# First hand-synchronised version of the DLRM top tower: embedding gather, transposes, packed Gram matmuls, pair repacking and a three-layer MLP

A Trainium2 kernel in raw Bass, reviewed for correctness before it was run.

## The reference

~~~python
import numpy as np
import jax
import jax.numpy as jnp
def _softmax(x, axis=-1):
    return jax.nn.softmax(x, axis=axis)
def _gelu(x):
    return jax.nn.gelu(x, approximate=True)
def _silu(x):
    return jax.nn.silu(x)
def _sigmoid(x):
    return jax.nn.sigmoid(x)
def _layernorm(x, axis=-1, eps=1e-05):
    m = jnp.mean(x, axis=axis, keepdims=True)
    v = jnp.var(x, axis=axis, keepdims=True)
    return (x - m) / jnp.sqrt(v + eps)
def _scatter_add(tgt, idx, src, axis=0):
    return tgt.at[idx].add(src)
def _segment_sum(src, seg, n):
    return jax.ops.segment_sum(src, seg, n)
kernel_name = 'mk_dlrm_tower_d1_rec_r8_d43d44'
def setup_inputs(seed: int=0):
    np.random.seed(seed)
    _w = jnp.asarray
    def _rec_inputs():
        import jax
        import jax.numpy as jnp
        _tk = jax.random.key(seed)
        ids = jnp.stack([jax.random.randint(jax.random.fold_in(_tk, 200 + f), (512,), 0, v, jnp.int32) for f, v in enumerate([12500, 125000, 1000, 1250, 12500, 12500, 1000, 1000, 1000, 1250, 1250, 12500, 12500, 1000, 12500, 1250, 12500, 12500, 12500, 1000, 1000, 1000, 1000, 1000, 1000, 1000])], axis=1)
        tbl_0 = 0.05 * jax.random.normal(jax.random.fold_in(_tk, 500 + 0), (12500, 128), jnp.float32)
        tbl_1 = 0.05 * jax.random.normal(jax.random.fold_in(_tk, 500 + 1), (125000, 128), jnp.float32)
        tbl_2 = 0.05 * jax.random.normal(jax.random.fold_in(_tk, 500 + 2), (1000, 128), jnp.float32)
        tbl_3 = 0.05 * jax.random.normal(jax.random.fold_in(_tk, 500 + 3), (1250, 128), jnp.float32)
        tbl_4 = 0.05 * jax.random.normal(jax.random.fold_in(_tk, 500 + 4), (12500, 128), jnp.float32)
        tbl_5 = 0.05 * jax.random.normal(jax.random.fold_in(_tk, 500 + 5), (12500, 128), jnp.float32)
        tbl_6 = 0.05 * jax.random.normal(jax.random.fold_in(_tk, 500 + 6), (1000, 128), jnp.float32)
        tbl_7 = 0.05 * jax.random.normal(jax.random.fold_in(_tk, 500 + 7), (1000, 128), jnp.float32)
        tbl_8 = 0.05 * jax.random.normal(jax.random.fold_in(_tk, 500 + 8), (1000, 128), jnp.float32)
        tbl_9 = 0.05 * jax.random.normal(jax.random.fold_in(_tk, 500 + 9), (1250, 128), jnp.float32)
        tbl_10 = 0.05 * jax.random.normal(jax.random.fold_in(_tk, 500 + 10), (1250, 128), jnp.float32)
        tbl_11 = 0.05 * jax.random.normal(jax.random.fold_in(_tk, 500 + 11), (12500, 128), jnp.float32)
        tbl_12 = 0.05 * jax.random.normal(jax.random.fold_in(_tk, 500 + 12), (12500, 128), jnp.float32)
        tbl_13 = 0.05 * jax.random.normal(jax.random.fold_in(_tk, 500 + 13), (1000, 128), jnp.float32)
        tbl_14 = 0.05 * jax.random.normal(jax.random.fold_in(_tk, 500 + 14), (12500, 128), jnp.float32)
        tbl_15 = 0.05 * jax.random.normal(jax.random.fold_in(_tk, 500 + 15), (1250, 128), jnp.float32)
        tbl_16 = 0.05 * jax.random.normal(jax.random.fold_in(_tk, 500 + 16), (12500, 128), jnp.float32)
        tbl_17 = 0.05 * jax.random.normal(jax.random.fold_in(_tk, 500 + 17), (12500, 128), jnp.float32)
        tbl_18 = 0.05 * jax.random.normal(jax.random.fold_in(_tk, 500 + 18), (12500, 128), jnp.float32)
        tbl_19 = 0.05 * jax.random.normal(jax.random.fold_in(_tk, 500 + 19), (1000, 128), jnp.float32)
        tbl_20 = 0.05 * jax.random.normal(jax.random.fold_in(_tk, 500 + 20), (1000, 128), jnp.float32)
        tbl_21 = 0.05 * jax.random.normal(jax.random.fold_in(_tk, 500 + 21), (1000, 128), jnp.float32)
        tbl_22 = 0.05 * jax.random.normal(jax.random.fold_in(_tk, 500 + 22), (1000, 128), jnp.float32)
        tbl_23 = 0.05 * jax.random.normal(jax.random.fold_in(_tk, 500 + 23), (1000, 128), jnp.float32)
        tbl_24 = 0.05 * jax.random.normal(jax.random.fold_in(_tk, 500 + 24), (1000, 128), jnp.float32)
        tbl_25 = 0.05 * jax.random.normal(jax.random.fold_in(_tk, 500 + 25), (1000, 128), jnp.float32)
        _rk = jax.random.fold_in(_tk, 7)
        r_bottom_output = -0.000520686 + 1.00062 * jax.random.normal(jax.random.fold_in(_rk, 101), (512, 128), jnp.float32)
        W_top1 = 0.0456912 * jax.random.normal(jax.random.fold_in(_tk, 801), (479, 512), jnp.float32)
        W_top2 = 0.0441942 * jax.random.normal(jax.random.fold_in(_tk, 802), (512, 256), jnp.float32)
        W_top3 = 0.0625 * jax.random.normal(jax.random.fold_in(_tk, 803), (256, 1), jnp.float32)
        b_top1 = jnp.zeros((512,), jnp.float32)
        b_top2 = jnp.zeros((256,), jnp.float32)
        return (r_bottom_output, ids, tbl_0, tbl_1, tbl_2, tbl_3, tbl_4, tbl_5, tbl_6, tbl_7, tbl_8, tbl_9, tbl_10, tbl_11, tbl_12, tbl_13, tbl_14, tbl_15, tbl_16, tbl_17, tbl_18, tbl_19, tbl_20, tbl_21, tbl_22, tbl_23, tbl_24, tbl_25, W_top1, b_top1, W_top2, b_top2, W_top3)
    r_bottom_output, ids, tbl_0, tbl_1, tbl_2, tbl_3, tbl_4, tbl_5, tbl_6, tbl_7, tbl_8, tbl_9, tbl_10, tbl_11, tbl_12, tbl_13, tbl_14, tbl_15, tbl_16, tbl_17, tbl_18, tbl_19, tbl_20, tbl_21, tbl_22, tbl_23, tbl_24, tbl_25, W_top1, b_top1, W_top2, b_top2, W_top3 = _rec_inputs()
    def _L0_rec_setup():
        import jax, jax.numpy as jnp
        import numpy as np
        NUM_FEATURES = 27
        _TRIU_I, _TRIU_J = np.triu_indices(NUM_FEATURES, k=1)
        key = jax.random.key(seed)
        k1, k2 = jax.random.split(key)
        bottom_output = jax.random.normal(k1, (2048, 128), dtype=jnp.float32)
        embeddings = jax.random.normal(k2, (2048, 26, 128), dtype=jnp.float32)
        return {'bottom_output': bottom_output, 'embeddings': embeddings}
    _L0_rec_all = _L0_rec_setup()
    _L0_rec_in = {k: v for k, v in _L0_rec_all.items() if k in ()}
    del _L0_rec_all
    return {'r_bottom_output': r_bottom_output, 'ids': ids, 'tbl_0': tbl_0, 'tbl_1': tbl_1, 'tbl_2': tbl_2, 'tbl_3': tbl_3, 'tbl_4': tbl_4, 'tbl_5': tbl_5, 'tbl_6': tbl_6, 'tbl_7': tbl_7, 'tbl_8': tbl_8, 'tbl_9': tbl_9, 'tbl_10': tbl_10, 'tbl_11': tbl_11, 'tbl_12': tbl_12, 'tbl_13': tbl_13, 'tbl_14': tbl_14, 'tbl_15': tbl_15, 'tbl_16': tbl_16, 'tbl_17': tbl_17, 'tbl_18': tbl_18, 'tbl_19': tbl_19, 'tbl_20': tbl_20, 'tbl_21': tbl_21, 'tbl_22': tbl_22, 'tbl_23': tbl_23, 'tbl_24': tbl_24, 'tbl_25': tbl_25, 'W_top1': W_top1, 'b_top1': b_top1, 'W_top2': W_top2, 'b_top2': b_top2, 'W_top3': W_top3}
def reference(r_bottom_output, ids, tbl_0, tbl_1, tbl_2, tbl_3, tbl_4, tbl_5, tbl_6, tbl_7, tbl_8, tbl_9, tbl_10, tbl_11, tbl_12, tbl_13, tbl_14, tbl_15, tbl_16, tbl_17, tbl_18, tbl_19, tbl_20, tbl_21, tbl_22, tbl_23, tbl_24, tbl_25, W_top1, b_top1, W_top2, b_top2, W_top3):
    import jax
    import jax.numpy as jnp
    def _L0_rec_ref(bottom_output, embeddings):
        import jax, jax.numpy as jnp
        import numpy as np
        NUM_FEATURES = 27
        _TRIU_I, _TRIU_J = np.triu_indices(NUM_FEATURES, k=1)
        all_emb = jnp.concatenate([bottom_output[:, None, :], embeddings], axis=1)
        gram = jnp.einsum('bfd,bgd->bfg', all_emb, all_emb)
        return gram[:, _TRIU_I, _TRIU_J]
    e = jnp.stack([tbl_0[ids[:, 0]], tbl_1[ids[:, 1]], tbl_2[ids[:, 2]], tbl_3[ids[:, 3]], tbl_4[ids[:, 4]], tbl_5[ids[:, 5]], tbl_6[ids[:, 6]], tbl_7[ids[:, 7]], tbl_8[ids[:, 8]], tbl_9[ids[:, 9]], tbl_10[ids[:, 10]], tbl_11[ids[:, 11]], tbl_12[ids[:, 12]], tbl_13[ids[:, 13]], tbl_14[ids[:, 14]], tbl_15[ids[:, 15]], tbl_16[ids[:, 16]], tbl_17[ids[:, 17]], tbl_18[ids[:, 18]], tbl_19[ids[:, 19]], tbl_20[ids[:, 20]], tbl_21[ids[:, 21]], tbl_22[ids[:, 22]], tbl_23[ids[:, 23]], tbl_24[ids[:, 24]], tbl_25[ids[:, 25]]], axis=1)
    z = _L0_rec_ref(r_bottom_output, e)
    z = z.reshape(z.shape[0], -1)
    h = jnp.concatenate([z, r_bottom_output], axis=1)
    h = jnp.maximum(h @ W_top1 + b_top1, 0.0)
    h = jnp.maximum(h @ W_top2 + b_top2, 0.0)
    y = h @ W_top3
    return y
_drawn_inputs = setup_inputs
def setup_inputs(seed=0):
    import zlib
    import numpy as np
    out = dict(_drawn_inputs(seed))
    spreads = {'b_top1': (0.0, 0.1), 'b_top2': (0.0, 0.1)}
    factors = {}
    for name, (base, spread) in spreads.items():
        noise = np.random.default_rng([zlib.crc32(name.encode()), seed]).standard_normal(out[name].shape)
        drawn = base * np.exp(spread * noise) if base else spread * noise
        out[name] = jnp.asarray(drawn.astype(out[name].dtype))
    for name, factor in factors.items():
        out[name] = (out[name] * factor).astype(out[name].dtype)
    return out
~~~

## The kernel

A first version; none has passed the check yet.

The kernel gathers 26 embedding rows per sample with indirect DMAs and transposes all 27 features on TensorE into a 32-slot layout. It then forms the pairwise dot products four samples at a time. The Vector and Scalar engines move the diagonal blocks of each packed Gram product into a partition layout that matches a host-permuted W_top1, so the triangle selection becomes zero rows in the weights. Three matmul layers follow, with ReLU and bias on ScalarE. Explicit semaphores pipeline the MLP of one 128-sample tile behind the transposes of the next.

~~~python
from contextlib import ExitStack
import concourse.bass as bass
from concourse import mybir
F32 = mybir.dt.float32
I32 = mybir.dt.int32
ALU = mybir.AluOpType
ACT = mybir.ActivationFunctionType
P = 128
B = 512
D = 128
NTAB = 26
NF = NTAB + 1
TILES = B // P
SLOT = 32
QUADS = (NF + 3) // 4
PACK = P // SLOT
HALF = 64
NMM = HALF // PACK
PAIR_COLS = NF - 1
KG = (PAIR_COLS + 3) // 4
H1, H2 = 512, 256
N1, N2 = H1 // P, H2 // P
def quad_slots(q):
    return range(4 * q, min(4 * q + 4, NF))
def build(nc, bottom, ids, tables, w1_pairs, w1_bottom, b1, w2, b2, w3, out):
    ctx = ExitStack()
    with ctx:
        def sb(name, shape, dt=F32):
            return ctx.enter_context(nc.sbuf_tensor(name, shape, dt))
        def ps(name, shape, dt=F32):
            return ctx.enter_context(nc.psum_tensor(name, shape, dt))
        def sem(name):
            return ctx.enter_context(nc.semaphore(name))
        idx = sb("idx", [P, TILES, NTAB], I32)
        emb = sb("emb", [P, TILES, NF, D])
        embT = sb("embT", [P, B, SLOT])
        pairs = sb("pairs", [P, KG, B])
        w1p = sb("w1p", [P, KG, H1])
        w1b = sb("w1b", [P, H1])
        w2s = sb("w2s", [P, N1, H2])
        w3s = sb("w3s", [P, N2])
        b1s = sb("b1s", [P, N1])
        b2s = sb("b2s", [P, N2])
        h1 = sb("h1", [P, TILES, N1, P])
        h2 = sb("h2", [P, TILES, N2, P])
        y = sb("y", [1, B])
        ident = sb("ident", [P, P])
        tr_ps = ps("tr_ps", [P, 2, 4, P])
        gram_ps = ps("gram_ps", [P, NMM, P])
        h1_ps = ps("h1_ps", [P, N1, P])
        h2_ps = ps("h2_ps", [P, 4, P])
        s_idx = sem("s_idx")
        s_bottom = sem("s_bottom")
        s_w1 = sem("s_w1")
        s_w2 = sem("s_w2")
        s_gather = [[sem(f"s_gather_{t}_{q}") for q in range(QUADS)] for t in range(TILES)]
        s_ident0 = sem("s_ident0")
        s_ident = sem("s_ident")
        s_pad = sem("s_pad")
        s_tr = sem("s_tr")
        s_trD = sem("s_trD")
        s_trA = sem("s_trA")
        s_gram = sem("s_gram")
        s_pairD = sem("s_pairD")
        s_pairA = sem("s_pairA")
        s_h1mm = sem("s_h1mm")
        s_h1 = sem("s_h1")
        s_h2mm = sem("s_h2mm")
        s_h2 = sem("s_h2")
        s_ymm = sem("s_ymm")
        s_y = sem("s_y")
        s_out = sem("s_out")
        block = ctx.enter_context(nc.Block())
        @block.sync
        def _(sp):
            sp.dma_start(idx[:], ids.rearrange("(t p) f -> p t f", p=P)).then_inc(s_idx, 16)
            sp.dma_start(emb[:, :, 0, :], bottom.rearrange("(t p) d -> p t d", p=P)).then_inc(s_bottom, 16)
            sp.dma_start(w1p[:], w1_pairs).then_inc(s_w1, 16)
            sp.dma_start(w1b[:], w1_bottom).then_inc(s_w1, 16)
            sp.dma_start(b1s[:], b1).then_inc(s_w1, 16)
            sp.dma_start(w2s[:], w2.rearrange("(k p) n -> p k n", p=P)).then_inc(s_w2, 16)
            sp.dma_start(b2s[:], b2).then_inc(s_w2, 16)
            sp.dma_start(w3s[:], w3).then_inc(s_w2, 16)
            sp.wait_ge(s_y, TILES)
            sp.dma_start(out.rearrange("b o -> o b"), y[:]).then_inc(s_out, 16)
            sp.wait_ge(s_out, 16)
        @block.gpsimd
        def _(pool):
            nc.gpsimd.memset(ident[:], 0.0).then_inc(s_ident0, 1)
            pool.wait_ge(s_ident0, 1)
            nc.gpsimd.affine_select(out=ident[:], in_=ident[:], compare_op=ALU.not_equal, fill=1.0, base=0,
                                    pattern=[[-1, P]], channel_multiplier=1).then_inc(s_ident, 1)
            pool.wait_ge(s_idx, 16)
            for t in range(TILES):
                for q in range(QUADS):
                    for slot in quad_slots(q):
                        if slot:
                            f = slot - 1
                            pool.indirect_dma_start(
                                emb[:, t, slot, :], None, tables[f],
                                bass.IndirectOffsetOnAxis(ap=idx[:, t, f:f + 1], axis=0),
                            ).then_inc(s_gather[t][q], 16)
        def quad_number(t, q):
            return t * QUADS + q
        def wait_embT(eng, t, q):
            n = quad_number(t, q)
            eng.wait_ge(s_trD, n // 2 + 1)
            if n:
                eng.wait_ge(s_trA, (n + 1) // 2)
        @block.tensor
        def _(pe):
            def transposes(t, q):
                n = quad_number(t, q)
                if n >= 2:
                    pe.wait_ge(s_trA if n % 2 else s_trD, n // 2)
                if q == 0 and t == 0:
                    pe.wait_ge(s_bottom, 16)
                pe.wait_ge(s_gather[t][q], 16 * sum(1 for s in quad_slots(q) if s))
                for k, slot in enumerate(quad_slots(q)):
                    last = nc.tensor.transpose(tr_ps[:, n % 2, k, :], emb[:, t, slot, :], ident[:])
                last.then_inc(s_tr, 1)
            def gram(t, h):
                g = 2 * t + h
                if h == 0:
                    wait_embT(pe, t, QUADS - 1)
                if g:
                    pe.wait_ge(s_pairD, g)
                    pe.wait_ge(s_pairA, g)
                for m in range(NMM):
                    b0 = t * P + h * HALF + m * PACK
                    last = nc.tensor.matmul(gram_ps[:, m, 0:PACK * PAIR_COLS],
                                            embT[:, b0:b0 + PACK, :].rearrange("p b s -> p (b s)"),
                                            embT[:, b0:b0 + PACK, 1:NF], start=True, stop=True)
                last.then_inc(s_gram, 1)
            def layer1(t):
                pe.wait_ge(s_pairD, 2 * t + 2)
                pe.wait_ge(s_pairA, 2 * t + 2)
                if t:
                    pe.wait_ge(s_h1, N1 * t)
                bs = slice(t * P, (t + 1) * P)
                for n in range(N1):
                    ns = slice(n * P, (n + 1) * P)
                    nc.tensor.matmul(h1_ps[:, n, :], w1b[:, ns], embT[:, bs, 0], start=True, stop=False)
                    for g in range(KG):
                        rows = min(4, PAIR_COLS - 4 * g) * SLOT
                        last = nc.tensor.matmul(h1_ps[:, n, :], w1p[0:rows, g, ns], pairs[0:rows, g, bs],
                                                start=False, stop=(g == KG - 1))
                last.then_inc(s_h1mm, 1)
            def layer2(t):
                pe.wait_ge(s_h1, N1 * (t + 1))
                if t:
                    pe.wait_ge(s_h2, N2 * t)
                    pe.wait_ge(s_y, t)
                for n in range(N2):
                    for k in range(N1):
                        last = nc.tensor.matmul(h2_ps[:, n, :], w2s[:, k, n * P:(n + 1) * P], h1[:, t, k, :],
                                                start=(k == 0), stop=(k == N1 - 1))
                last.then_inc(s_h2mm, 1)
            def layer3(t):
                pe.wait_ge(s_h2, N2 * (t + 1))
                for k in range(N2):
                    last = nc.tensor.matmul(h2_ps[0:1, 2, :], w3s[:, k:k + 1], h2[:, t, k, :],
                                            start=(k == 0), stop=(k == N2 - 1))
                last.then_inc(s_ymm, 1)
            pe.wait_ge(s_ident, 1)
            for t in range(TILES + 1):
                for q in range(QUADS):
                    if t:
                        if q == 0:
                            if t == 1:
                                pe.wait_ge(s_pad, 1)
                            gram(t - 1, 0)
                        if q == 1:
                            gram(t - 1, 1)
                        if q == 2:
                            if t == 1:
                                pe.wait_ge(s_w1, 48)
                            layer1(t - 1)
                        if q == 3:
                            if t == 1:
                                pe.wait_ge(s_w2, 48)
                            layer2(t - 1)
                        if q == 4:
                            layer3(t - 1)
                    if t < TILES:
                        transposes(t, q)
        def move_quad(copy, t, q, done):
            n = quad_number(t, q)
            w = len(quad_slots(q))
            copy(embT[:, t * P:(t + 1) * P, 4 * q:4 * q + w].rearrange("p b s -> p s b"),
                 tr_ps[:, n % 2, 0:w, :]).then_inc(done, 1)
        def move_pairs(copy, t, h, samples, done):
            b0 = t * P + h * HALF
            for s in samples:
                for jj in range(4):
                    gs = len(range(jj, PAIR_COLS, 4))
                    src = gram_ps[s * SLOT:(s + 1) * SLOT, :, s * PAIR_COLS + jj:(s + 1) * PAIR_COLS:4]
                    dst = pairs[jj * SLOT:(jj + 1) * SLOT, 0:gs, b0 + s:b0 + HALF:PACK]
                    last = copy(dst.rearrange("p g m -> p m g"), src)
            last.then_inc(done, 1)
        @block.vector
        def _(dve):
            nc.vector.memset(embT[:, :, NF:SLOT], 0.0).then_inc(s_pad, 1)
            for t in range(TILES + 1):
                for q in range(QUADS):
                    if t and q < 2:
                        dve.wait_ge(s_gram, 2 * (t - 1) + q + 1)
                        move_pairs(nc.vector.tensor_copy, t - 1, q, (0, 1), s_pairD)
                    if t < TILES and quad_number(t, q) % 2 == 0:
                        dve.wait_ge(s_tr, quad_number(t, q) + 1)
                        move_quad(nc.vector.tensor_copy, t, q, s_trD)
        @block.scalar
        def _(act):
            for t in range(TILES + 1):
                for q in range(QUADS):
                    if t and q < 2:
                        act.wait_ge(s_gram, 2 * (t - 1) + q + 1)
                        move_pairs(nc.scalar.copy, t - 1, q, (2, 3), s_pairA)
                    if t and q == 2:
                        act.wait_ge(s_h1mm, t)
                        for n in range(N1):
                            nc.scalar.activation(h1[:, t - 1, n, :], h1_ps[:, n, :], ACT.Relu,
                                                 bias=b1s[:, n:n + 1]).then_inc(s_h1, 1)
                    if t and q == 3:
                        act.wait_ge(s_h2mm, t)
                        for n in range(N2):
                            nc.scalar.activation(h2[:, t - 1, n, :], h2_ps[:, n, :], ACT.Relu,
                                                 bias=b2s[:, n:n + 1]).then_inc(s_h2, 1)
                    if t and q == 4:
                        act.wait_ge(s_ymm, t)
                        nc.scalar.copy(y[:, (t - 1) * P:t * P], h2_ps[0:1, 2, :]).then_inc(s_y, 1)
                    if t < TILES and quad_number(t, q) % 2 == 1:
                        act.wait_ge(s_tr, quad_number(t, q) + 1)
                        move_quad(nc.scalar.copy, t, q, s_trA)
def kernel(**inputs):
    import numpy as np
    import concourse.bacc as bacc
    from concourse.bass_utils import run_bass_kernel_spmd
    npairs = NF * (NF - 1) // 2
    w1 = np.asarray(inputs["W_top1"])
    i, j = np.triu_indices(NF, k=1)
    w1_pairs = np.zeros((P, KG, H1), w1.dtype)
    w1_pairs[SLOT * ((j - 1) % 4) + i, (j - 1) // 4] = w1[:npairs]
    laid = {
        "bottom": inputs["r_bottom_output"],
        "ids": inputs["ids"],
        "w1_pairs": w1_pairs,
        "w1_bottom": w1[npairs:],
        "b1": np.asarray(inputs["b_top1"]).reshape(N1, P).T,
        "w2": inputs["W_top2"],
        "b2": np.asarray(inputs["b_top2"]).reshape(N2, P).T,
        "w3": np.asarray(inputs["W_top3"]).reshape(N2, P).T,
    }
    for f in range(NTAB):
        laid[f"tbl_{f}"] = inputs[f"tbl_{f}"]
    nc = bacc.Bacc("TRN2", target_bir_lowering=False, num_devices=1)
    arrays, aps = {}, {}
    for name, a in laid.items():
        a = np.ascontiguousarray(a)
        arrays[f"in_{name}"] = a
        aps[name] = nc.dram_tensor(f"in_{name}", a.shape, mybir.dt.from_np(a.dtype), kind="ExternalInput").ap()
    out = nc.dram_tensor("out_y", (B, 1), F32, kind="ExternalOutput").ap()
    build(nc, aps["bottom"], aps["ids"], [aps[f"tbl_{f}"] for f in range(NTAB)], aps["w1_pairs"], aps["w1_bottom"],
          aps["b1"], aps["w2"], aps["b2"], aps["w3"], out)
    r = run_bass_kernel_spmd(nc, [arrays], core_ids=[0])
    return r.results[0]["out_y"]
~~~

## The check

The check is the build for the chip, then a run in the instruction-level simulator with its race detector on. The run must end, and the outputs must be finite and agree with the reference within bounds. The ways it can end:

A. it passes
B. a data race: two accesses to the same memory (SBUF, PSUM or DRAM) that nothing orders, a PSUM bank conflict among them
C. a semaphore race: a wait that different increments can meet, or an increment or clear that is not ordered with a wait and can change what the wait sees
D. deadlock or hang: instructions wait on each other for ever, whether the build finds the cycle, the simulator stops, or the run times out
E. NaN or inf turns up in an output or on the way
F. wrong values: finite, but they differ from the reference by more than the check allows
G. a read of memory that was never written or still holds another tile's data, or an access out of bounds
H. the build refuses the kernel: no space, an operand or instruction that the hardware rules do not allow, or a check of the builder such as low-precision accumulation
I. the chip stops the program with an error

## The review, before the run

**Space.** The SBUF tensors total about 171 KB per partition, led by `embT` at 65,536 B and `emb` at 55,296 B, which fits. PSUM is 2 + 4 + 1 + 1 = 8 banks, exactly full. Each 104-column Gram output starts at a multiple of 512 B, so none crosses a bank.

**Transpose ring.** Quad n uses bank `n % 2`; DVE drains even n and ACT drains odd n.
- Before quad n, PE waits on that engine for `n // 2`. This is exactly the number of quads up to n-2 that the engine has moved.
- `wait_embT` at n=6 asks for s_trD ≥ 4 (quads 0, 2, 4, 6) and s_trA ≥ 3 (1, 3, 5), which is correct. Odd n also works.

**Gather.** `s_gather[t][q]` is waited at 48 for q=0 (slot 0 is the bottom row) and for q=6 (three slots), else 64. Each wait is the full sum, so no partial set of DMA increments can meet it. The same holds for `s_w1` and `s_w2` at 48. Slot 0 of every tile comes from the one `s_bottom` DMA.

**gram_ps.** PE rewrites it only after `s_pairD` and `s_pairA` both reach g = 2t+h. Each engine increments once per half, on its last copy, and relies on in-order completion.

DVE and ACT read the same four banks concurrently. DVE takes samples 0, 1 (partitions 0–63) and ACT takes 2, 3 (64–127). The Trainium skill's PSUM page puts collisions at bank × 32-partition quadrant, so these reads are legal. A detector that worked by whole bank would object.

**h1_ps and h2_ps.**
- `layer1` waits for `s_h1` ≥ 4t before reuse.
- `layer2` waits for `s_h2` ≥ 2t and `s_y` ≥ t. `layer3` shares that bank and waits for `s_h2` ≥ 2(t+1).
- PE therefore never writes either bank while ACT reads it. Accumulation groups run one after another, so a `start=True` clears no open group's bits.

**Bias loads.** ACT never waits for `s_w1` or `s_w2`. PE does before layers 1 and 2, and ACT then waits on `s_h1mm` or `s_h2mm`, so the order is transitive.

**Deadlock.** In trip t, PE runs gram(t-1,0), transposes(t,0), gram(t-1,1), transposes(t,1), then the layers. DVE and ACT drain in that order: pairs or layer output first, then the quad. No wait precedes its producer, and the trip t=4 skips transposes on all engines. `s_y` reaches 4 for the output DMA.

**Layout.** The Gram entry at row 32s+i, column 26s+(j-1) goes to partition 32·jj+i, group (j-1)//4, with jj=(j-1)%4. The host places weights at the same index. Group counts are 7, 7, 6, 6, and the last group contracts only 64 rows, so no unwritten part of `pairs` is read. The strided destination `b0 + s:b0 + HALF:PACK` has 16 columns for every s. W_top1 splits as 351 + 128 rows, matching the reference's concatenation.

**Uninitialised data.** Slots 27–31 are zeroed, and PE waits on `s_pad` before the first Gram. Gram columns 104–127 and the unused fourth transpose slot are never read. Entries with i ≥ j are finite and meet zero weights.

**Same-engine hazards.** In SBUF, only `ident` is written and then rewritten by one engine, and `s_ident0` covers it. `embT`, `pairs`, `h1`, `h2` and `y` have distinct columns per tile, so none is reused.

**Builder rules.** The Gram matmul pairs a [128, 4, 26] moving operand with a flat 104-column output; the element counts agree. The pair copies shift data between partition quadrants, with 32 partitions starting at multiples of 32. Operands are fp32 throughout, so numerics look comfortable.

**Least trusted place.** `move_pairs`: two engines share the Gram banks, their writes interleave in `pairs`, strides are uneven and quadrants shift. The numbers close, but it leans most on detector granularity and builder shape handling.

A 69%, B 10%, C 2%, D 3%, E 1%, F 4%, G 2%, H 8%, I 1%

Forecast: A

## The result

The version passed the check.

## Why

The version passed, so the build accepted every operand and the race detector found nothing to report on this run. No ablation is shown; each slip named below is not run.

**Transpose ring.** Two banks serve all quads. `pe.wait_ge(s_trA if n % 2 else s_trD, n // 2)` holds quad n until quad n-2 has left the same bank. The engine that drains that bank has then drained exactly n // 2 quads of that parity. A wait one smaller would let PE write a bank that DVE or ACT may still be reading.

**embT before the Gram.** The last quad of the first tile is n = 6, and `wait_embT` asks for four DVE moves and three ACT moves. The last quad of the next tile is n = 13, and it asks for seven of each. Both are the exact counts. Writing `n // 2` in place of `(n + 1) // 2` would give the same count for even n, 3 at n = 6 and 10 at n = 20. For odd n = 13 it would give 6 instead of 7 and miss the last ACT move.

**gram_ps.** PE refills the four banks only after `pe.wait_ge(s_pairD, g)` and `pe.wait_ge(s_pairA, g)`. Each engine increments once per half, on its last copy of eight. DVE reads partitions 0–63 and ACT reads 64–127, so the two never share a quadrant of a bank. Splitting the work by `jj` instead of by sample would put both engines on the same quadrants.

**pairs.** The two engines write interleaved columns: `b0 + s:b0 + HALF:PACK` gives samples 0 and 1 to DVE, 2 and 3 to ACT. The bytes are disjoint. `layer1` waits for both counters at 2t + 2 before it reads.

**Unwritten memory.** `memset(embT[:, :, NF:SLOT], 0.0)` fills slots 27–31, and PE waits on `s_pad` before the first Gram. Without the fill, the Gram matmul would read slots 27–31, which nothing wrote, and zero weights do not cover that. The last group of `pairs` is written on 64 rows only, and `rows = min(4, PAIR_COLS - 4 * g) * SLOT` contracts just those 64. A constant 128 would read rows that nothing wrote.

**Selecting the triangle.** Device and host place pair (i, j) at partition 32·((j-1) % 4) + i, group (j-1) // 4. Entries with i ≥ j are finite and meet zero weights.

**Shared result bank.** Layers 2 and 3 both use `h2_ps`. `layer2` waits for `s_h2` and `s_y` of the earlier tile, and `layer3` waits for `N2 * (t + 1)`. PE therefore never writes the bank while ACT reads it, and each accumulation group ends before the next `start=True`.

**DMA counts.** Every wait on a semaphore shared by several loads asks for the whole sum: 48 for `s_w1` and `s_w2`, and 48 or 64 per gather quad.

**Not settled.** The pass does not give the error margin, nor show which waits were tight in time. It does not show whether DVE and ACT in fact read one Gram bank at the same moment.

## On a chip

The Trainium skill's PSUM page reports that two engines on different 32-partition quadrants of one bank ran clean on trn2, which supports the split Gram reads. Nothing shown runs this kernel on a chip, so the pair copies that move 32 partitions to another quadrant and the real accuracy of the fp32 matmuls remain open there.

## The review in hindsight

The forecast was right. The deciding step was counting each wait against its producers, above all `n // 2` on the transpose ring, the worked case n = 6, and the two Gram counters at g. Matching the device layout to the host's weight index settled the pair order, and the 64-row last group closed the unwritten read in `pairs`.

The place it trusted least, `move_pairs`, did hold. It stated openly that its confidence there leaned on detector granularity and on builder shape handling, and the pass answers the second but not fully the first.

One part was thinner than the rest. "Odd n also works" and "No wait precedes its producer" were stated without numbers. Working n = 13 and walking the layers at q = 2, 3 and 4 on PE and ACT would have supported them: PE issues each layer before that q's transposes, and ACT evacuates the layer before that q's quad.

## What to carry to other kernels

When two engines drain one ring by parity, write out the required count for an odd and an even last index, because one formula can be right for one and short for the other. When two engines share a PSUM bank and nothing orders their accesses, split the work by 32-partition quadrant, which is the unit the PSUM page measured collisions by. When zero weights mask unwanted entries, check that every masked entry is written and finite, and that a short last group contracts only the rows it has. Where several DMAs share a semaphore, wait for their full sum; the Trainium skill's page "DMA: Bandwidth & Descriptors" explains that a partial count does not say which bytes have landed.
